# A change to a kernel

A Trainium2 kernel in Tile. Each change is traced through the code before it is run; then its result is given, and at the end why.

## The inputs

From the reference program:

~~~python
kernel_name = 'mk_conv_seq_d2_conv_nchw96_9faea7'
~~~

The reference program's inputs, by name, type and shape:

~~~text
x: float32 [32, 96, 56, 56]
L0_conv_w1: float32 [576, 96, 1, 1]
L0_conv_g1: float32 [576]
L0_conv_b1: float32 [576]
L0_conv_m1: float32 [576]
L0_conv_v1: float32 [576]
L0_conv_w2: float32 [576, 1, 3, 3]
L0_conv_g2: float32 [576]
L0_conv_b2: float32 [576]
L0_conv_m2: float32 [576]
L0_conv_v2: float32 [576]
L0_conv_se_w1: float32 [24, 576, 1, 1]
L0_conv_se_b1: float32 [24]
L0_conv_se_w2: float32 [576, 24, 1, 1]
L0_conv_se_b2: float32 [576]
L0_conv_w3: float32 [96, 576, 1, 1]
L0_conv_g3: float32 [96]
L0_conv_b3: float32 [96]
L0_conv_m3: float32 [96]
L0_conv_v3: float32 [96]
L1_conv_fdh_w: float32 [96, 1, 7, 1]
L1_conv_fdh_b: float32 [96]
L1_conv_fdw_w: float32 [96, 1, 1, 7]
L1_conv_fdw_b: float32 [96]
L1_conv_cp1_w: float32 [24, 288, 1, 1]
L1_conv_cp1_b: float32 [24]
L1_conv_cp2_w: float32 [96, 24, 1, 1]
L1_conv_cp2_b: float32 [96]
L1_conv_sdh_w: float32 [3, 1, 15, 1]
L1_conv_sdh_b: float32 [3]
L1_conv_sdw_w: float32 [3, 1, 1, 15]
L1_conv_sdw_b: float32 [3]
L1_conv_sr1_w: float32 [3, 1, 3, 3]
L1_conv_sr1_b: float32 [3]
L1_conv_sr2_w: float32 [1, 3, 1, 1]
L1_conv_sr2_b: float32 [1]
L1_conv_off_w: float32 [18, 101, 3, 3]
L1_conv_off_b: float32 [18]
L1_conv_dg1_w: float32 [50, 101, 3, 3]
L1_conv_dg1_b: float32 [50]
L1_conv_dg2_w: float32 [1, 50, 1, 1]
L1_conv_dg2_b: float32 [1]
L1_conv_base_w: float32 [96, 96, 3, 3]
L1_conv_base_b: float32 [96]
L1_conv_def_w: float32 [96, 96, 3, 3]
L1_conv_def_b: float32 [96]
L1_conv_bn_g: float32 [96]
L1_conv_bn_b: float32 [96]
~~~

## The kernel

This version passes the check below. Parts that the changes do not touch are left out, as marked.

~~~python
from contextlib import ExitStack
import concourse.bass as bass
import concourse.tile as tile
from concourse import mybir, bass_isa
from concourse._compat import with_exitstack
FP = mybir.dt.float32
I32 = mybir.dt.int32
AF = mybir.ActivationFunctionType
ALU = mybir.AluOpType
AX = mybir.AxisListType
PSUM = bass.MemoryType.PSUM
DRAM = bass.MemoryType.DRAM
MAGIC = 12582912.0
C, H, W = 96, 56, 56
HW = H * W
HID, RED = 576, 24
NCH = 5
RB = 8
NB = H // RB
NBW = RB * W
HP, WP = H + 2, W + 2
V = W // 2 + 1
UB = H // NB
CA = C + 5
CJ = CA + 3
NOFF, NTAP = 18, 9
TPE = 3, 1, 5
PD = 2
HY, WY = H + 2 * PD, W + 2 * PD
ER = 7
EW = ER * W
NBD = H // RB
BW = NBW
TS = 4
NTX = W // TS
NTH = NTX // 2
TP = TS * TS
GROUPS = ((0, 3),), ((3, 5), (5, 7))
REACH = PD
SB = TS + 2 * REACH
NS = SB * SB
KP = NTAP * TP
BC = 64
QC = 32
KA = 7
DMID = CA // 2
OFF0 = 64
MAUX = OFF0 + NOFF
MID = C // 4
PT = 2 * W
TQ = RB // 2
GP = 112
GT = BW // GP
NP = C // 2
NPB = 16
NE = 6
CG = 8
NG = C // 2 // CG
WX = 64
NQB = 8
KG = 3
AHEAD = 1
READY = 1
KS = 15
TAB = HP * WP
EPS = 1e-5
HH = H // 2
HB = HH * W
SPREAD = 0.45
UNITS = [(c, 0) for c in range(4)] + [(4, None)] + [(c, 1) for c in range(4)]
def fake_quant(nc, pool, w, parts, tag):
    flat = w if len(w.shape) == 2 else w.rearrange("p a b -> p (a b)")
    n = flat.shape[1]
    mx = pool.tile([parts, 1], FP, name=f"mx_{tag}")
    nc.vector.tensor_reduce(mx, flat, AX.X, ALU.max, apply_absolute_value=True)
    top = pool.tile([parts, 1], FP, name=f"top_{tag}")
    nc.gpsimd.partition_all_reduce(top, mx, parts, bass_isa.ReduceOp.absmax)
    r127 = 1.0 / 127.0
    q0 = pool.tile([parts, 1], FP, name=f"q0_{tag}")
    nc.vector.tensor_scalar(q0, top, r127, None, ALU.mult)
    rest = pool.tile([parts, 1], FP, name=f"rest_{tag}")
    nc.vector.scalar_tensor_tensor(rest, q0, -128.0, top, ALU.mult, ALU.add)
    nc.vector.tensor_tensor(rest, rest, q0, ALU.add)
    scale = pool.tile([parts, 1], FP, name=f"scale_{tag}")
    nc.vector.scalar_tensor_tensor(scale, rest, r127, q0, ALU.mult, ALU.add)
    inv = pool.tile([parts, 1], FP, name=f"inv_{tag}")
    nc.vector.reciprocal(inv, scale)
    q = pool.tile([parts, n], FP, name=f"q_{tag}")
# ... lines 89 to 92 left out
def bn_affine(nc, pool, g, b, m, v, tag):
    shape = list(g.shape)
    std = pool.tile(shape, FP, name=f"std_{tag}")
    nc.vector.tensor_scalar(std, v, EPS, None, ALU.add)
    nc.scalar.activation(std, std, AF.Sqrt)
    nc.vector.reciprocal(std, std)
    inv = pool.tile(shape, FP, name=f"bninv_{tag}")
    nc.vector.tensor_tensor(inv, g, std, ALU.mult)
    sh = pool.tile(shape, FP, name=f"bnsh_{tag}")
    nc.vector.tensor_tensor(sh, m, inv, ALU.mult)
    nc.vector.tensor_tensor(sh, b, sh, ALU.subtract)
    return inv, sh
def bank(p):
    return p["mm"].tile([128, 512], FP, name="mm")
def hidden_constants(tc, ctx, a, p):
    nc = tc.nc
    cp = ctx.enter_context(tc.tile_pool(name="l0c", bufs=1))
    w = p["w0"] = {}
    for name, shape in (("w1", [C, HID]), ("w2", [128, NCH, 9]), ("w3", [128, NCH, C])):
        w[name] = cp.tile(shape, FP, name=name)
        nc.sync.dma_start(w[name], a[name + "L"])
    for name in ("sew1", "seb1", "sew2", "seb2"):
        w[name] = cp.tile(list(a[name].shape), FP, name=name)
        nc.scalar.dma_start(w[name], a[name])
    for name, parts in (("w1", C), ("w2", 128), ("w3", 128)):
        with tc.tile_pool(name=f"fq{name}", bufs=1) as tp:
            fake_quant(nc, tp, w[name], parts, name)
    with tc.tile_pool(name="l0v", bufs=1) as tp:
        vec = tp.tile([128, 8, NCH], FP, name="vec")
        nc.scalar.dma_start(vec, a["hidvec"])
        vec3 = tp.tile([C, 4], FP, name="vec3")
        nc.scalar.dma_start(vec3, a["bn3"])
        for n, v in ((1, vec[:, :4]), (2, vec[:, 4:]), (3, vec3.unsqueeze(2))):
            inv, sh = bn_affine(nc, tp, v[:, 0], v[:, 1], v[:, 2], v[:, 3], n)
            for key, t in ((f"inv{n}", inv), (f"sh{n}", sh)):
                w[key] = cp.tile(list(t.shape), FP, name=key)
                nc.vector.tensor_copy(w[key], t)
    p["hp"] = [cp.tile([128, HH + 2, WP], FP, name=f"hp{i}") for i in range(2)]
# ... lines 131 to 133 left out
def expand(nc, p, xts, unit):
# ... lines 135 to 141 left out
    def piece(parts, row0, rows):
        pt = bank(p)
        for p0, hf in parts:
            r0 = row0 - 1 + hf
            nc.tensor.matmul(pt[p0 : p0 + w1.shape[1], : rows * W], w1, xts[hf][:, r0 * W : (r0 + rows) * W],
                             start=True, stop=True)
        lo = parts[0][0]
        hi = parts[-1][0] + w1.shape[1]
        nc.scalar.activation(h1[lo:hi, row0 : row0 + rows, 1 : 1 + W],
                             pt[lo:hi, : rows * W].rearrange("p (h w) -> p h w", h=rows), AF.Silu,
                             bias=sh[lo:hi], scale=inv[lo:hi])
    if half is None:
        nc.vector.memset(h1[:64, 0, :], 0.0)
        nc.vector.memset(h1[64:, HH + 1, :], 0.0)
# ... lines 156 to 167 left out
def diagonals(nc, p):
    v = p["vp"].tile([128, NTAP, NTH, 2, TP], FP, name="v")
    v = v.rearrange("p k t s n -> p (k t s n)")[:, : NCH * len(TPE) * 128].rearrange("p (c k m) -> p c k m", c=NCH, m=128)
    for ch in range(NCH):
        for i, k in enumerate(TPE):
            nc.scalar.mul(v[:, ch, i], p["w"]["ident"], p["w0"]["w2"][:, ch, k : k + 1])
    return v
def hidden(tc, p, x, xn, h2d, pooled, defer):
    nc = tc.nc
    w = p["w0"]
    def rows_of(x, half):
        xt = p["xt"].tile([C, (HH + 1) * W], FP, name="xt")
        r0 = half * (HH - 1)
        nc.sync.dma_start(xt, x[:, r0 : r0 + HH + 1].rearrange("c h w -> c (h w)"))
        return xt
    xts = p.pop("xts", None) or [rows_of(x, 0), rows_of(x, 1)]
    for _ in expand(nc, p, xts, UNITS[0]):
        yield
    def finish(u, acc):
        ch = UNITS[u][0]
        flat = acc.rearrange("p h w -> p (h w)")
        nc.scalar.activation(flat, flat, AF.Silu, bias=w["sh2"][:, ch : ch + 1], scale=w["inv2"][:, ch : ch + 1],
                             accum_out=pooled[:, u : u + 1])
        nc.scalar.dma_start(h2d[u], flat)
    before = None
    for u, (ch, half) in enumerate(UNITS):
        h1 = p["h1"]
        more = expand(nc, p, xts, UNITS[u + 1]) if u + 1 < len(UNITS) else iter(())
        if xn is not None and u in (5, 8):
            p.setdefault("xts", []).append(rows_of(xn, int(u == 8)))
        acc = p["acch"].tile([128, HH, W], FP, name="acch")
        rows_of_tap = lambda dy: (int(half == 0 and dy == 0), HH - int(half == 1 and dy == 2))
        diag = p.get("diag")
        taps = [k for k in (4, 0, 1, 2, 3, 5, 6, 7, 8) if diag is None or k not in TPE]
        parts = []
        if diag is not None:
            for r0 in range(0, HH, ER):
                pt = bank(p)[:, :EW].rearrange("p (h w) -> p h w", h=ER)
                for i, k in enumerate(TPE):
# ... lines 207 to 209 left out
                    nc.tensor.matmul(pt[:, lo - r0 : hi - r0], diag[:, ch, i], h1[:, dy + lo : dy + hi, dx : dx + W],
                                     start=(i == 0), stop=(i == len(TPE) - 1))
                parts.append((slice(r0, r0 + ER), pt))
            next(more, None)
            yield
        for n, k in enumerate(taps):
# ... lines 216 to 226 left out
            if n % 2:
                if n == 3 and before:
                    finish(u - 1, before)
                next(more, None)
                yield
        for _ in more:
            pass
        before = acc
    defer(lambda: finish(len(UNITS) - 1, before))
def sigmoid(nc, out, src, bias):
    nc.scalar.activation(out, src, AF.Tanh, bias=bias, scale=0.5)
    nc.vector.tensor_scalar(out, out, 0.5, 0.5, ALU.mult, ALU.add)
def squeeze(nc, p, pooled):
    w = p["w0"]
    p1 = p["acc"].tile([128, 512], FP, name="acc")
    for u, (ch, _) in enumerate(UNITS):
        nc.tensor.matmul(p1[:RED, 0:1], w["sew1"][:, ch], pooled[:, u : u + 1],
                         start=(u == 0), stop=(u == len(UNITS) - 1))
    s1 = p["sp"].tile([RED, 1], FP, name="s1")
# ... lines 246 to 249 left out
    s2 = p["sp"].tile([128, NCH], FP, name="s2")
# ... lines 251 to 253 left out
    w3s = p["w3s"].tile([128, NCH, C], FP, name="w3s")
# ... lines 255 to 257 left out
def project_loads(nc, p, h2d, q, half):
    u0, u1 = ((0, NCH - 1), (NCH - 1, len(UNITS)))[half]
    hq = p["hq"].tile([128, u1 - u0, EW], FP, name=f"hq{half}")
    nc.sync.dma_start(hq, h2d[u0:u1, :, q * EW : (q + 1) * EW].rearrange("u p n -> p u n"))
    return [(UNITS[u][0], hq[:, u - u0]) for u in range(u0, u1)]
def residual_load(nc, p, x, q):
    xr = p["xc"].tile([C, EW], FP, name="xc")
    nc.gpsimd.dma_start(xr, x[:, q * ER : (q + 1) * ER].rearrange("c h w -> c (h w)"))
    return xr
def project(nc, p, rows):
    w, w3s = p["w0"], p["w3scaled"]
    pts = []
    for half in range(2):
        pts.append(bank(p))
        mine = [(ch, hq) for ch, hq in rows[half] if ch < NCH - 1]
        for i, (ch, hq) in enumerate(mine):
# ... lines 274 to 276 left out
    (_, both), = [r for r in rows[1] if r[0] == NCH - 1]
# ... lines 278 to 281 left out
    for half in range(2):
        o = p["o"].tile([C, EW], FP, name="o")
        nc.scalar.activation(o, pts[half][:C, :EW], AF.Identity, bias=w["sh3"], scale=w["inv3"])
        outs.append(o)
    yield outs
def dft_mag(nc, p, src, gate=None):
    w = p["w"]
    hwc = src.rearrange("c (h w) -> h c w", h=H)
    s1 = p["s1p"].tile([2 * WX, NP, 2 * V], FP, name="s1")
    if gate is None:
        parts = p["sq"].tile([2 * WX, 2, NPB * V], FP, name="sq")[: 2 * H, :, : NG * W].rearrange("p k (g w) -> p k g w", g=NG)
    x2s = []
    def load(g):
        if g < NG:
            x2 = p["x2"][p["n_x2"] % len(p["x2"])]
            p["n_x2"] += 1
            for half in range(2):
                c0 = half * C // 2 + g * CG
                nc.sync.dma_start(x2[half * H : (half + 1) * H, :, :W], hwc[:, c0 : c0 + CG])
            x2s.append(x2)
    def weigh(g):
        if gate is not None and g < NG:
            nc.gpsimd.tensor_tensor(x2s[g][:, :, :W], x2s[g][:, :, :W], gate.unsqueeze(1).to_broadcast([2 * H, CG, W]), ALU.mult)
    def sums(g):
        sq = bank(p)[: 2 * H, : CG * W].rearrange("h (c w) -> h c w", c=CG)
        nc.scalar.activation(sq, x2s[g][:, :, :W], AF.Square)
        for k, t in enumerate((x2s[g][:, :, :W], sq)):
            nc.vector.tensor_reduce(parts[:, k, g], t.rearrange("h c w -> h w c"), AX.X, ALU.add)
    for g in range(3):
        load(g)
    for _ in range(2):
# ... lines 313 to 315 left out
    yield
    if gate is not None:
        yield
    for g in range(NG):
        pt = bank(p)
        for i in range(CG // 2):
            nc.tensor.matmul(pt[:, i * 4 * V : (i + 1) * 4 * V],
                             x2s[g][:, 2 * i : 2 * i + 2, :].rearrange("h c w -> h (c w)"), w["FU"],
                             start=True, stop=True)
        if gate is None:
            sums(g)
        weigh(g + 2)
# ... lines 328 to 331 left out
    if gate is None:
        p["sums"] = p["sp"].tile([2 * H, 2, W], FP, name="sums")
# ... lines 334 to 337 left out
    for q0 in range(0, NP // 2, NQB):
        sq = p["sq"].tile([2 * WX, 2, 2, n], FP, name="sq")
# ... lines 340 to 354 left out
def resized_spectrum(nc, p, mag, name, scale=None):
    m2 = p["sp"].tile([2 * WX, V], FP, name=f"m_{name}")
    if scale is not None:
        nc.vector.tensor_tensor(mag, mag, scale.unsqueeze(2).to_broadcast([2 * WX, NP, V]), ALU.mult)
    nc.vector.tensor_reduce(m2, mag.rearrange("p q u -> p u q"), AX.X, ALU.add)
    yield
    pf = p["acc"].tile([128, 512], FP, name="acc")
    nc.tensor.matmul(pf[:V, : 2 * W], m2, p["w"]["RT2"], start=True, stop=True)
    rs = p["sp"].tile([V, 2, W], FP, name=name)
    nc.scalar.copy(rs.rearrange("p m w -> p (m w)"), pf[:V, : 2 * W])
    p["resized"] = rs
    yield
def attend(tc, p, b, x, h2d, pooled, x1, given=False):
    nc = tc.nc
    w = p["w"]
    if not given:
        NQ = HH // ER
# ... lines 372 to 374 left out
        for _ in range(2):
            yield
        for q in range(NQ):
            at = q, q + NQ
            xrs = [residual_load(nc, p, x, k) for k in at]
            outs = project(nc, p, rows)
            next(outs)
            yield
            if q + 1 < NQ:
                first = project_loads(nc, p, h2d, q + 1, 0)
            yield
            os = next(outs)
            if q + 1 < NQ:
                rows = [first, project_loads(nc, p, h2d, q + 1, 1)]
# ... lines 389 to 396 left out
    s3 = p["sp"].tile([H, 2, W], FP, name="s3")
    pm = p["acc"].tile([128, 512], FP, name="acc")
# ... lines 399 to 404 left out
    mas = p["sp"].tile([2 * WX, 2, NP], FP, name="mas")
    edge = p["sp"].tile([2 * WX, NP, NE], FP, name="edge")
# ... lines 407 to 409 left out
    for m in range(2):
        we = p["sp"].tile([2 * WX, NP, NE], FP, name="we")
        nc.vector.tensor_tensor(we, edge, w["wa"][:, m], ALU.mult)
        nc.vector.tensor_reduce(mas[:, m], we, AX.X, ALU.add)
    qs = p["sp"].tile([2 * WX, 2, 3, NP], FP, name="qs")
# ... lines 415 to 418 left out
    pc = p["acc"].tile([128, 512], FP, name="acc")
    for k in range(3):
        nc.tensor.matmul(pc[:NP, 8 + 2 * k : 10 + 2 * k], qs[:, 0, k], w["two"], start=True, stop=True)
    g = p["sp"].tile([NP, 3, 2], FP, name="g")
# ... lines 423 to 427 left out
    c1 = p["sp"].tile([2 * MID, 1], FP, name="c1")
# ... lines 429 to 431 left out
    c2 = p["sp"].tile([2 * MID, 2 * WX], FP, name="c2")
    nc.vector.tensor_scalar(c2, w["twoT"], c1, None, ALU.mult)
    ca = p["ca"].tile([C, 1], FP, name="ca")
# ... lines 435 to 438 left out
    cx = p["sp"].tile([2 * WX, NP], FP, name="cx")
# ... lines 440 to 442 left out
    p1 = p["acc"].tile([128, 512], FP, name="acc")
    t1 = p["sp"].tile([W, 3, H], FP, name="t1")
# ... lines 445 to 453 left out
    p2 = p["acc"].tile([128, 512], FP, name="acc")
# ... lines 455 to 459 left out
    p3 = p["acc"].tile([128, 512], FP, name="acc")
    r = p["sp"].tile([H, 3, W], FP, name="r")
# ... lines 462 to 466 left out
    sa = p["sp"].tile([H, W], FP, name="sa")
    nc.vector.tensor_scalar(sa, r[:, 0], w["sr2_w"](0, H), None, ALU.mult)
    for m in (1, 2):
        nc.vector.scalar_tensor_tensor(sa, r[:, m], w["sr2_w"](m, H), sa, ALU.mult, ALU.add)
    p4 = p["acc"].tile([128, 512], FP, name="acc")
    nc.tensor.matmul(p4[: 2 * H, :W], w["dup"], sa, start=True, stop=True)
    sa = p["sp"].tile([2 * H, W], FP, name="sa2")
    sigmoid(nc, sa, p4[: 2 * H, :W], w["half"]("sr2_b", 2 * H))
    yield
    sad = p["dp"].tile([1, HW], FP, name="sad")
    nc.gpsimd.dma_start(sad.rearrange("o (h w) -> (o h) w", h=H), sa[:H])
    p["sa", b] = sad
    yield
    yield from dft_mag(nc, p, x1, sa)
    yield
    yield from resized_spectrum(nc, p, p["magnitude"], "fy", cx)
    fy = p["resized"]
    pz = p["acc"].tile([128, 512], FP, name="acc")
    for m in range(2):
        nc.tensor.matmul(pz[:H, H : H + W], w["rows2"][:, m], fy[:, m], start=(m == 0), stop=(m == 1))
    fq = p["sp"].tile([H, W], FP, name="fq")
    nc.scalar.copy(fq, pz[:H, H : H + W])
    yield
    fqd = p["dp"].tile([1, H, W], FP, name="fqd")
    nc.gpsimd.dma_start(fqd.rearrange("o h w -> (o h) w"), fq)
    p["fq", b] = fqd
def load_rows(nc, p, yp, b, x1, r0, r1):
    rows = yp[:C, PD + r0 : PD + r1, PD : PD + W]
    nc.sync.dma_start(rows, x1.rearrange("c (h w) -> c h w", h=H)[:, r0:r1])
    sab = p["q2"].tile([C, RB, W], FP, name="sab")[:, : r1 - r0]
    nc.gpsimd.dma_start(sab, p["sa", b].rearrange("o (h w) -> o h w", h=H)[:, r0:r1].to_broadcast([C, r1 - r0, W]))
    return rows, sab
def attend_rows(nc, p, b, rows, sab):
    nc.vector.scalar_tensor_tensor(rows, rows, p["ca", b], sab, ALU.mult, ALU.mult)
def load_freq(nc, p, yp, b, r0, r1):
    nc.sync.dma_start(yp[CA - 1 : CA, PD + r0 : PD + r1, PD : PD + W], p["fq", b][:, r0:r1])
def conv3(nc, out, weights, yp, channels, j):
    view = out.rearrange("p (h w) -> p h w", h=RB)
    for k in range(NTAP):
        dy, dx = divmod(k, 3)
        r0 = j * RB + dy + PD - 1
        nc.tensor.matmul(view, weights[:, k], yp[:channels, r0 : r0 + RB, dx + PD - 1 : dx + PD - 1 + W],
                         start=(k == 0), stop=(k == NTAP - 1))
def aux_conv(nc, p, yp, j):
    w = p["w"]
    pa = bank(p)
    conv3(nc, pa[:MAUX, :BW], w["aux"], yp, CA, j)
    hid = p["hid"].tile([DMID, BW], FP, name="hid")
    nc.scalar.activation(hid, pa[:DMID, :BW], AF.Relu, bias=w["dg1b"])
    return hid, pa[OFF0 : OFF0 + NOFF, :BW]
def joint_conv(nc, p, yp, j, hid):
    w = p["w"]
    pa = bank(p)
    conv3(nc, pa[:, :BW], w["joint"], yp, CJ, j)
    nc.scalar.activation(hid, pa[:DMID, :BW], AF.Relu, bias=w["dg1b"][:DMID])
    yb = p["yb"].tile([C, BW], FP, name="yb")
    yield yb, pa[OFF0 : OFF0 + NOFF, :BW]
    nc.scalar.activation(yb[BC:], pa[OFF0 + QC :, :BW], AF.Identity, bias=w["cv"]("base_b")[BC:])
    pb = bank(p)
    for k in range(NTAP):
        dy, dx = divmod(k, 3)
        r0 = j * RB + dy + PD - 1
        nc.tensor.matmul(pb[k % 2 * BC : (k % 2 + 1) * BC, :BW].rearrange("p (h w) -> p h w", h=RB), w["base"][:, k],
                         yp[:C, r0 : r0 + RB, dx + PD - 1 : dx + PD - 1 + W], start=(k < 2), stop=(k > NTAP - 3))
    yield
    nc.scalar.activation(yb[:BC], pb[:BC, :BW], AF.Identity, bias=w["cv"]("base_b")[:BC])
    yield
    nc.vector.tensor_tensor(yb[:BC], yb[:BC], pb[BC:, :BW], ALU.add)
def offsets(nc, p, yp, j, top, hid, ybs, hds):
    w = p["w"]
    joint = joint_conv(nc, p, yp, j, hid)
    yb, pa = next(joint)
    ybs.append(yb)
    at = p["off"].tile([NOFF, NTX, 2, TP], FP, name="at")
    for s in range(2):
        nc.vector.tensor_copy(at[:, :, s].rearrange("o t (r c) -> o t r c", r=TS),
                              pa[:, s * BW // 2 : (s + 1) * BW // 2].rearrange("o (r t c) -> o t r c", r=TS, t=NTX))
    yield
    od = p["dp"].tile([NTX, 2, NOFF, TP], FP, name="od")
    nc.gpsimd.dma_start(od.rearrange("t s o p -> o (t s) p"), at.rearrange("o t s p -> o (t s) p"))
    yield
    next(joint)
    yield
    next(joint)
    yield
    next(joint, None)
    nc.vector.tensor_reduce(top, at.rearrange("o t s p -> o (t s p)"), AX.X, ALU.max, apply_absolute_value=True)
    for _ in range(4):
        yield
    ht = p["ht"].tile([SB * NTX, 4, KP], FP, name="ht")
    src = od.rearrange("t s o p -> t (s o p)").unsqueeze(0).to_broadcast([SB, NTX, 4 * KP])
    nc.sync.dma_start(ht.rearrange("q n k -> q (n k)"), src)
    for _ in range(6):
        yield
    p["tc"].keep_in_program_order(nc.scalar.activation(ht, ht, AF.Abs, bias=w["blk"]))
    nc.scalar.activation(ht, ht, AF.Relu, bias=w["one"], scale=-1.0)
    yield
    hd = p["dp"].tile([4, SB, NTX, KP], FP, name="hd")
    nc.scalar.dma_start(hd.rearrange("x i t n -> (i t) x n"), ht)
    hds.append(hd)
def weights_load(nc, p, hd, h):
    src = hd.rearrange("n i t k -> n i (t k)")[:, :, h * NTH * KP : (h + 1) * NTH * KP]
    wc = p["wc"].tile([2 * NS, NTH * KP], FP, name="wc")
    wr = p["wr"].tile([2 * NS, NTH * KP], FP, name="wr")
    for s in range(2):
        ps = slice(s * NS, (s + 1) * NS)
        nc.sync.dma_start(wc[ps], src[2 * s].unsqueeze(0).to_broadcast([SB, SB, NTH * KP]))
        nc.sync.dma_start(wr[ps], src[2 * s + 1].unsqueeze(1).to_broadcast([SB, SB, NTH * KP]))
    return wc, wr
def weights(nc, wc, wr):
    nc.vector.tensor_tensor(wc, wc, wr, ALU.mult)
    return wc
def block_channels(nc, p, yp, j, h):
    yt = p["yt"].tile([2 * NS, NTH, C], FP, name="yt")
    yb = p["ybl"].tile([C, NTH, 2, SB, SB], FP, name="ybl")
    src = yp[:C, j * RB : j * RB + SB, h * NTH * TS : h * NTH * TS + SB]
    for s in range(2):
        blocks = bass.AP(src.tensor, src.offset + s * TS * WY, [src.ap[0], [TS, NTH], [WY, SB], [1, SB]])
        nc.gpsimd.tensor_copy(yb[:, :, s], blocks)
    for lo, hi in ((0, 4), (4, NTH)):
        pt = bank(p)
        for t in range(lo, hi):
            nc.tensor.transpose(pt[:, (t - lo) * C : (t - lo + 1) * C], yb[:, t].rearrange("c s r x -> c (s r x)"),
                                p["w"]["ident"][:C, :C])
        nc.scalar.copy(yt[:, lo:hi].rearrange("p t c -> p (t c)"), pt[:, : (hi - lo) * C])
    return yt
def sample_tiles(nc, p, yt, s, v, group):
    pts = [(bank(p), bank(p)) for _ in group]
    for (lo, hi), pt in zip(group, pts):
        for t in range(lo, hi):
            for k in range(2):
                ps = slice(k * NS, (k + 1) * NS)
                nc.tensor.matmul(pt[k][:C, (t - lo) * KP : (t - lo + 1) * KP], yt[ps, t], s[ps, t * KP : (t + 1) * KP],
                                 start=True, stop=True)
    for (lo, hi), pt in zip(group, pts):
        for k in range(2):
            nc.scalar.copy(v[:C, :, lo:hi, k].rearrange("c k t p -> c t k p"),
                           pt[k][:C, : (hi - lo) * KP].rearrange("c (t k p) -> c t k p", t=hi - lo, k=NTAP))
def pack(nc, v):
    for i in range(3):
        nc.scalar.copy(v[C:, 1 + 2 * i : 3 + 2 * i], v[i * QC : (i + 1) * QC, KA:])
def deform(nc, p, pd, v, h):
    out = pd[:C, :BW].rearrange("c (q w) -> c q w", q=RB)[:, :, h * W // 2 : (h + 1) * W // 2]
    for k in range(KA):
        ks = slice(0, 128 if k else C)
        nc.tensor.matmul(out.rearrange("c q (t x) -> c t q x", x=TS), p["w"]["def"][ks, k],
                         v[ks, k].rearrange("c t s (r x) -> c t (s r) x", r=TS),
                         start=(k == 0), stop=(k == KA - 1))
def gate_of(nc, p, hid):
    pg = bank(p)
    nc.tensor.matmul(pg[:C, :BW], p["w"]["dg2"], hid, start=True, stop=True)
    return gate_from(nc, p, pg)
def gate_from(nc, p, pg):
    gate = p["q1"].tile([C, BW], FP, name="gate")
    nc.scalar.activation(gate, pg[:C, :BW], AF.Tanh, bias=p["w"]["half"]("dg2_b", C), scale=0.5)
    return gate
def gates_of(nc, p, hid):
    pgs = bank(p), bank(p)
    for i, pg in enumerate(pgs):
        ps = slice(i * NS, i * NS + DMID)
        nc.tensor.matmul(pg[:C, :BW], p["w"]["dg2p"][ps], hid[ps], start=True, stop=True)
    return [gate_from(nc, p, pg) for pg in pgs]
def base_conv(nc, p, j, yp):
    pb = bank(p)
    conv3(nc, pb[:C, :BW], p["w"]["base"], yp, C, j)
    yb = p["q1"].tile([C, BW], FP, name="yb")
    nc.scalar.activation(yb, pb[:C, :BW], AF.Identity, bias=p["w"]["cv"]("base_b"))
    return yb
def combine(nc, p, j, pd, yb, gate, st):
    z = p["q2"].tile([C, BW], FP, name="z")
    nc.vector.scalar_tensor_tensor(z, pd[:C, :BW], p["w"]["cv"]("def_b"), yb, ALU.add, ALU.subtract)
    nc.vector.scalar_tensor_tensor(z, gate, 1.0, z, ALU.add, ALU.mult)
    nc.vector.scalar_tensor_tensor(z, z, 0.5, yb, ALU.mult, ALU.add)
    nc.vector.bn_stats(st[:, j], z)
    return z
def constants(tc, ctx, a, p, gather=False):
    nc = tc.nc
    cp = ctx.enter_context(tc.tile_pool(name="l1c", bufs=1))
    w = p["w"] = {}
    p["cp"] = cp
    def load(name, key=None, bcast=None):
        src = a[name]
        shape = list(src.shape)
        if bcast:
            shape[0] = bcast
            src = src.to_broadcast(shape)
        t = cp.tile(shape, FP, name=f"c_{name}")
        nc.scalar.dma_start(t, src)
        w[key or name] = t
        return t
    load("ident")
    load("halves2")
    w["fold"], w["dup"] = w["halves2"][:, :H], w["halves2"][:H]
    for name in ("FU", "GV", "RT2", "two", "rows2"):
        load(name)
    if gather:
        load("baseW", "base")
        load("auxW", "aux")
    else:
        load("base0W", "base")
        load("jointW", "joint")
    load("defW" if gather else "def7", "def")
    load("cp1")
    for name in ("cp2", "cp2X", "twoT"):
        load(name)
    load("cp2bX")
    load("dg1b")
    load("blk")
    if gather:
        load("grid")
# ... lines 677 to 684 left out
    hv = cp.tile([2 * H, 3], FP, name="halves")
# ... lines 686 to 690 left out
    w["dg2"] = cp.tile([DMID, C], FP, name="dg2r")
    nc.vector.tensor_copy(w["dg2"], dg2.to_broadcast([DMID, C]))
    if not gather:
        w["dg2p"] = cp.tile([2 * NS, C], FP, name="dg2p")
        for i in range(2):
            nc.sync.dma_start(w["dg2p"][i * NS : i * NS + DMID], w["dg2"])
    w["one"] = cp.tile([NTX * SB, 1], FP, name="one")
    nc.gpsimd.memset(w["one"], 1.0)
    w["eps6"] = cp.tile([128, 1], FP, name="eps6")
    nc.gpsimd.memset(w["eps6"], 1e-6)
    wa = cp.tile([2 * WX, 2, NP, NE], FP, name="wa")
    wb = cp.tile([2 * WX, 2, 3, NP], FP, name="wb")
    gb = cp.tile([C, 3], FP, name="gbias")
    with tc.tile_pool(name="l1w", bufs=1) as wp:
        def temp(name, bcast=None):
            src = a[name]
            shape = [bcast or src.shape[0]] + list(src.shape[1:])
            t = wp.tile(shape, FP, name=f"t_{name}")
            nc.scalar.dma_start(t, src.to_broadcast(shape) if bcast else src)
            return t
        ap, bp, fdh, fdw = temp("apad", 2 * WX), temp("bpad"), temp("fdhX"), temp("fdwX")
        ta = wp.tile([2 * WX, NP, NE], FP, name="ta")
        tb = wp.tile([2 * WX, 3, NP], FP, name="tb")
# ... lines 714 to 725 left out
        for k in range(3):
            j7 = wp.tile([C, 7], FP, name="j7")
# ... lines 728 to 730 left out
        pr = p["acc"].tile([128, 512], FP, name="acc")
        for k in range(3):
            nc.tensor.matmul(pr[: 2 * MID, 0:1], cpw[:, k], gb[:, k : k + 1], start=(k == 0), stop=(k == 2))
        w["cp1b"] = cp.tile([2 * MID, 1], FP, name="cp1bias")
        nc.vector.tensor_tensor(w["cp1b"], pr[: 2 * MID, 0:1], cb, ALU.add)
    w["wa"], w["wb"] = wa, wb
    thT = cp.tile([H, 3, H], FP, name="thT")
    twT = cp.tile([W, 3, W], FP, name="twT")
    tv = cp.tile([H, 3, 3, H], FP, name="tv")
    thM = cp.tile([V, H], FP, name="thM")
    with tc.tile_pool(name="l1b", bufs=1) as wp:
        shift, mirror = (wp.tile(list(a[k].shape), FP, name=k) for k in ("shift", "mirror"))
        nc.scalar.dma_start(shift, a["shift"])
        nc.scalar.dma_start(mirror, a["mirror"])
        def band(out, key, taps, of=shift, rows=H):
            for n, (i, s) in enumerate(taps):
                if n == 0:
                    nc.vector.tensor_scalar(out, of[:, s : s + H], w[key](i, rows), None, ALU.mult)
                else:
                    nc.vector.scalar_tensor_tensor(out, of[:, s : s + H], w[key](i, rows), out, ALU.mult, ALU.add)
# ... lines 751 to 757 left out
def padded(nc, p, a, images):
    cp = p["cp"]
    yps = [cp.tile([CJ, HY, WY], FP, name=f"yp{i}") for i in range(images)]
# ... lines 761 to 764 left out
    p["x2"], p["n_x2"] = [cp.tile([2 * H, CG, WX], FP, name=f"x2_{i}") for i in range(3)], 0
    for t in p["x2"]:
        nc.gpsimd.memset(t, 0.0)
    p["s4"] = [cp.tile([H, 3, WP], FP, name=f"s4_{i}") for i in range(2)]
    for t in p["s4"]:
        nc.gpsimd.memset(t, 0.0)
    return yps
def pools(tc, ctx, p, space, sizes):
    for name, bufs in sizes:
        kw = {"space": space} if space else {}
        p[name] = ctx.enter_context(tc.tile_pool(name=f"l1{name}", bufs=bufs, **kw))
def layers(tc, a, dp, x1d, zd, stats, far):
    nc = tc.nc
    B = x1d.shape[0]
    with ExitStack() as ctx:
        p = {"tc": tc, "dp": ctx.enter_context(tc.tile_pool(name="l1d", bufs=3, space=DRAM))}
# ... lines 781 to 784 left out
        top = p["cp"].tile([NOFF, NBD + 1], FP, name="top")
        nc.gpsimd.memset(top, 0.0)
        pools(tc, ctx, p, None, (("xt", 2), ("acch", 2), ("pl", 2), ("w3s", 1), ("hq", 1), ("o", 2),
                                 ("ca", 2), ("s1p", 1), ("xc", 2), ("sp", 1), ("sq", 1), ("q1", 3), ("q2", 2), ("hid", 2), ("yb", 4),
                                 ("off", 1), ("st", 2), ("ht", 1), ("wc", READY + AHEAD + 1), ("wr", AHEAD + 1), ("yt", 2), ("ybl", 1),
                                 ("vp", 2)))
        def first(b):
            if b >= B:
                return iter(())
            h2d = p["dp"].tile([len(UNITS), 128, HB], FP, name="h2d")
            pooled = p["pl"].tile([128, len(UNITS)], FP, name="pooled")
            held[b] = h2d, pooled
            return hidden(tc, p, a["x"][b], a["x"][b + 1] if b + 1 < B else None, h2d, pooled, lambda end: later.append((slot + 3, end)))
        def second(b):
            if b >= B:
                return iter(())
            h2d, pooled = held.pop(b)
            return attend(tc, p, b, a["x"][b], h2d, pooled, x1d[b])
        streams, later = [], []
        slot = 0
        def flush():
            while later:
                later.pop(0)[1]()
        held = {}
        count = lambda it: sum(1 for _ in it)
        p["diag"] = diagonals(nc, p)
        n_first = count(first(0))
        flush()
        n_second = n_ahead = 0
        ahead = first(1)
        due = 0.0
        def beside(steps):
            nonlocal due, n_ahead
            for _ in steps:
                due += SPREAD
                while n_ahead < due:
                    n_ahead += 1
                    next(ahead, None)
                yield
        for _ in beside(second(0)):
            n_second += 1
        slots = NBD * (NTX + 3)
        turn = NBD - 2
        def start(b, length):
            streams[:] = [[second(b + 1), 0, n_second, slot + 3, slot + length - 8],
                          [first(b + 2), 0, n_first, slot, slot + length]]
        def pump():
            nonlocal slot
            slot += 1
            for st in streams:
                due = st[2] * min(1.0, (slot - st[3]) / (st[4] - st[3]))
                while st[1] < due:
                    st[1] += 1
                    next(st[0], None)
            later.sort(key=lambda e: e[0])
            while later and later[0][0] <= slot:
                later.pop(0)[1]()
        def drain():
            for st in streams:
                for _ in st[0]:
                    pass
        filled = {}
        def refill(b, upto):
            upto = min(H, upto)
            r = filled.get(("y", b), 0)
            while ("sa", b) in p and r < upto:
                r1 = min(upto, r + RB)
                args = load_rows(nc, p, yp, b, x1d[b], r, r1)
                later.append((slot + 4, lambda args=args: attend_rows(nc, p, b, *args)))
                r = filled["y", b] = r1
            r = filled.get(("fq", b), 0)
            if ("fq", b) in p and r < upto:
                load_freq(nc, p, yp, b, r, upto)
                filled["fq", b] = upto
        def store(b, j, z):
            nc.gpsimd.dma_start(zd[b][:, j * BW : (j + 1) * BW], z)
        def join(n, pd, gate, st):
            b, j = bands[n]
            z = combine(nc, p, j, pd, ybs[n], gate, st)
            later.append((slot + 7, lambda: store(b, j, z)))
            if j == NBD - 1:
                nc.vector.bn_aggr(stats[:, b], st)
        def end_half(n, h, v, gate, st):
            if h == 0:
                pds[n] = p["pd"].tile([128, 512], FP, name="pd")
            deform(nc, p, pds[n], v, h)
            if h:
                pd = pds.pop(n)
                later.append((slot + 2, lambda: join(n, pd, gate, st)))
        ends, pds = [], {}
        def fill():
            for r in range(RB, H + 1, RB):
                refill(0, r)
                flush()
                yield
        for _ in beside(fill()):
            pass
        bands = [(b, j) for b in range(B) for j in range(NBD)]
        hids, gates, ybs, hds, ready = [], [], [], [], []
        def find(n):
            if n % 2 == 0:
                hids.append(p["hid"].tile([2 * NS, BW], FP, name="hid"))
            hid = hids[n // 2][n % 2 * NS : n % 2 * NS + DMID]
            return offsets(nc, p, yp, bands[n][1], top[:, n % NBD : n % NBD + 1], hid, ybs, hds)
        for n in range(2):
            for _ in beside(find(n)):
                pass
        for _ in ahead:
            pass
        flush()
        p.pop("diag")
        n_loads = 0
        loads = []
        def prepare(upto):
            nonlocal n_loads
            while n_loads < min(upto, 2 * len(hds)):
                n, m = divmod(n_loads, 2)
                loads.append(weights_load(nc, p, hds[n], m))
                n_loads += 1
        prepare(READY + AHEAD)
        for _ in range(READY):
            ready.append(weights(nc, *loads.pop(0)))
        yts = [block_channels(nc, p, yp, 0, 0)]
        start(0, turn * (NTX + 2))
        for n, (b, j) in enumerate(bands):
            if j == 0:
                st = p["st"].tile([C, NBD, 6], FP, name="st")
            if j == turn:
                drain()
                refill(b + 1, j * RB - PD)
                flush()
                start(b + 1, slots)
            more = find(n + 2) if n + 2 < len(bands) else iter(())
            next(more, None)
            for h in range(2):
                v = p["vp"].tile([128, NTAP, NTH, 2, TP], FP, name="v")
                prepare(2 * n + h + READY + AHEAD)
                s = ready.pop(0)
                yt = yts.pop(0)
                for i, group in enumerate(GROUPS):
                    sample_tiles(nc, p, yt, s, v, group)
                    for _ in range(group[0][0], group[-1][1]):
                        next(more, None)
                        pump()
                    if i == 0:
                        for end in ends:
                            end()
                        ends.clear()
                        if h == 1 and n + 1 < len(bands):
                            yts.append(block_channels(nc, p, yp, bands[n + 1][1], 0))
                        ready.extend(weights(nc, *ws) for ws in loads[:1])
                        del loads[:1]
                        if h == 0:
                            yts.append(block_channels(nc, p, yp, j, 1))
                pack(nc, v)
                if h == 0:
                    if n % 2 == 0:
                        gates.extend(gates_of(nc, p, hids[n // 2]))
                    gate = gates.pop(0)
                ends.append(lambda n=n, h=h, v=v, gate=gate, st=st: end_half(n, h, v, gate, st))
            for _ in more:
                pass
            pump()
            pump()
            pump()
            if b + 1 < B:
                refill(b + 1, (j + 1) * RB - PD if j < NBD - 1 else H)
            if j == NBD - 1:
                nc.vector.tensor_reduce(top[:, NBD:], top, AX.X, ALU.max)
        for end in ends:
            end()
        flush()
        every = p["cp"].tile([NOFF, 1], FP, name="every")
        nc.gpsimd.partition_all_reduce(every, top[:, NBD:], NOFF, bass_isa.ReduceOp.max)
        nc.vector.tensor_scalar(far, every, (SB - 1) / 2, None, ALU.is_gt)
def locate(nc, p, yp, j):
    w = p["w"]
    hid, pa = aux_conv(nc, p, yp, j)
    off = p["off"].tile([NOFF, BW], FP, name="off")
    nc.scalar.copy(off, pa)
    po = bank(p)
    for t in range(GT):
        nc.tensor.transpose(po[:GP, t * NOFF : (t + 1) * NOFF], off[:, t * GP : (t + 1) * GP],
                            w["ident"][:NOFF, :NOFF])
    px = p["ix"].tile([GP, GT, NTAP, 2], FP, name="px")
    nc.vector.tensor_tensor(
        px.rearrange("p t k x -> p t x k"), po[:GP, : GT * NOFF].rearrange("p (t x k) -> p t x k", t=GT, x=2),
        w["offb"].rearrange("p (x k) -> p x k", x=2).unsqueeze(1).to_broadcast([GP, GT, 2, NTAP]), ALU.add)
    nc.vector.tensor_tensor(
        px, px, w["grid"][:, j * GT : (j + 1) * GT].unsqueeze(2).to_broadcast([GP, GT, NTAP, 2]), ALU.add)
    pxf = px.rearrange("p t k x -> p (t k x)")
    nc.vector.tensor_scalar(pxf, pxf, -1.0, float(H), ALU.max, ALU.min)
    fl = p["ix"].tile([GP, GT * NTAP * 2], FP, name="fl")
    nc.vector.tensor_scalar(fl, pxf, MAGIC, MAGIC, ALU.add, ALU.subtract)
    up = p["ix"].tile([GP, GT * NTAP * 2], FP, name="up")
    nc.vector.tensor_tensor(up, fl, pxf, ALU.is_gt)
    nc.vector.tensor_tensor(fl, fl, up, ALU.subtract)
    wxy = p["ix"].tile([GP, GT * NTAP, 2, 2], FP, name="wxy")
    wf = wxy.rearrange("p n x f -> p (n x) f")
    nc.vector.tensor_tensor(wf[:, :, 1], pxf, fl, ALU.subtract)
    nc.vector.tensor_scalar(wf[:, :, 0], wf[:, :, 1], -1.0, 1.0, ALU.mult, ALU.add)
    wq = p["ix"].tile([GP, GT * NTAP, 2, 2], FP, name="wq")
    nc.vector.tensor_tensor(
        wq, wxy[:, :, 1, :].unsqueeze(3).to_broadcast([GP, GT * NTAP, 2, 2]),
        wxy[:, :, 0, :].unsqueeze(2).to_broadcast([GP, GT * NTAP, 2, 2]), ALU.mult)
    flv = fl.rearrange("p (n x) -> p n x", x=2)
    fi = p["ix"].tile([GP, GT * NTAP], FP, name="fi")
    nc.vector.scalar_tensor_tensor(fi, flv[:, :, 1], float(WP), flv[:, :, 0], ALU.mult, ALU.add)
    idx = p["ix"].tile([GP, GT * NTAP], I32, name="idx")
    nc.vector.tensor_scalar(idx, fi, float(WP + 1), None, ALU.add)
    return hid, wq, idx
def sample_table(nc, p, table, wq, idx, v, t):
    w = p["w"]
    sm = p["smp"].tile([GP, NTAP, C], FP, name="sm")
    for k0 in range(0, NTAP, KG):
        gt = p["gp"].tile([GP, KG, 4 * C], FP, name="gt")
        n0 = t * NTAP + k0
        for k in range(KG):
            nc.gpsimd.indirect_dma_start(
                out=gt[:, k, :], out_offset=None, in_=table,
                in_offset=bass.IndirectOffsetOnAxis(ap=idx[:, n0 + k : n0 + k + 1], axis=0))
        g4 = gt.rearrange("p k (f c) -> p (k f) c", f=4)
        wt = wq.rearrange("p n a f -> p (n a f)")[:, n0 * 4 : (n0 + KG) * 4]
        nc.vector.tensor_tensor(g4, g4, wt.unsqueeze(2).to_broadcast([GP, KG * 4, C]), ALU.mult)
        nc.vector.tensor_tensor(gt[:, :, : 2 * C], gt[:, :, : 2 * C], gt[:, :, 2 * C :], ALU.add)
        nc.vector.tensor_tensor(sm[:, k0 : k0 + KG], gt[:, :, :C], gt[:, :, C : 2 * C], ALU.add)
        pt = bank(p)
        for k in range(KG):
            nc.tensor.transpose(pt[:C, k * GP : (k + 1) * GP], sm[:, k0 + k], w["ident"][:GP, :GP])
        nc.scalar.copy(v[:, k0 : k0 + KG, t * GP : (t + 1) * GP],
                       pt[:C, : KG * GP].rearrange("c (k n) -> c k n", k=KG))
def attend_table(nc, p, yp, table, x1, q):
    cols = slice(q * NBW, (q + 1) * NBW)
    sab = p["q2"].tile([C, NBW], FP, name="sabq")
    nc.sync.dma_start(sab, p["sa", 0][:, cols].to_broadcast([C, NBW]))
    yq = p["xc"].tile([C, NBW], FP, name="xc")
    nc.sync.dma_start(yq, x1[:, cols])
    nc.vector.scalar_tensor_tensor(yq, yq, p["ca", 0], sab, ALU.mult, ALU.mult)
    nc.scalar.copy(yp[:C, PD + q * RB : PD + (q + 1) * RB, PD : PD + W], yq.rearrange("c (h w) -> c h w", h=RB))
    tab = table.rearrange("(r c) (k o) -> r c k o", r=HP, k=4)
    pt = bank(p)
    for t in range(TQ):
        nc.tensor.transpose(pt[:PT, t * C : (t + 1) * C], yq[:, t * PT : (t + 1) * PT], p["w"]["ident"][:C, :C])
    yt = p["q2"].tile([PT, TQ, C], FP, name="yt")
    nc.scalar.copy(yt.rearrange("p t c -> p (t c)"), pt[:PT, : TQ * C])
    for k in range(4):
        dr, dc = divmod(k, 2)
        for r2 in range(2):
            r0 = q * RB + r2 + 1 - dr
            nc.scalar.dma_start(
                tab[r0 : r0 + RB - 1 : 2, 1 - dc : 1 - dc + W, k, :].rearrange("t w c -> w t c"),
                yt[r2 * W : (r2 + 1) * W])
def gather_block(tc, a, dp, x1d, zd, stats):
    nc = tc.nc
    B = x1d.shape[0]
    sd = dp.tile([B, C, 2], FP, name="sd")
    with ExitStack() as ctx:
        p = {"dp": ctx.enter_context(tc.tile_pool(name="l1d", bufs=1, space=DRAM))}
# ... lines 1043 to 1045 left out
        table = dp.tile([TAB, 4 * C], FP, name="table")
        with tc.tile_pool(name="l1z", bufs=1) as zp:
            zt = zp.tile([116, TAB * C // 116], FP, name="zt")
# ... lines 1049 to 1054 left out
        with tc.For_i(0, B, 1) as b:
            st = p["sp"].tile([C, NBD, 6], FP, name="st")
            zo = p["dp"].tile([C, HW], FP, name="zo")
            xi = p["dp"].tile([C, HW], FP, name="xi")
# ... lines 1059 to 1064 left out
            for j in range(NBD):
                hid, wq, idx = locate(nc, p, yp, j)
                v = p["vp"].tile([C, NTAP, BW], FP, name="v")
# ... lines 1068 to 1074 left out
            mv = p["sp"].tile([C, 2], FP, name="mv")
# ... lines 1076 to 1079 left out
def normalise(tc, a, dp, x1s, zds, stats, out):
    nc = tc.nc
    NQ, QW = 3, HW // 4
    flat = lambda t: t.rearrange("c n -> (c n)").rearrange("(p m) -> p m", p=128)
    with tc.tile_pool(name="nc", bufs=1) as cp, tc.tile_pool(name="np", bufs=4) as tp:
        cv = cp.tile([C, len(CV)], FP, name="cv")
        nc.sync.dma_start(cv, a["cvec"])
        mv = cp.tile([C, 2], FP, name="mv")
        B = len(x1s)
        nc.vector.tensor_reduce(mv, stats.rearrange("c b s -> c s b"), AX.X, ALU.add)
        nc.vector.tensor_scalar(mv, mv, 1.0 / B, None, ALU.mult)
        apart = cp.tile([C, B], FP, name="apart")
        nc.vector.tensor_scalar(apart, stats[:, :, 0], mv[:, 0:1], None, ALU.subtract)
        spread = cp.tile([C, 1], FP, name="spread")
        nc.vector.scalar_tensor_tensor(apart, apart, 1.0 / B, apart, ALU.mult, ALU.mult, accum_out=spread)
        nc.vector.tensor_tensor(mv[:, 1:2], mv[:, 1:2], spread, ALU.add)
        col = lambda k: cv[:, CV.index(k) : CV.index(k) + 1]
        inv, sh = bn_affine(nc, cp, col("bn_g"), col("bn_b"), mv[:, 0:1], mv[:, 1:2], "z")
        four = cp.tile([C, 2, 4], FP, name="four")
        for k, v in enumerate((inv, sh)):
            nc.vector.tensor_copy(four[:, k], v.to_broadcast([C, 4]))
        fd = dp.tile([2, C, 4], FP, name="fd")
        nc.sync.dma_start(fd.rearrange("k c i -> c k i"), four)
        qv = cp.tile([128, 2, NQ], FP, name="qv")
        nc.sync.dma_start(qv, fd.rearrange("k c i -> k (c i)").rearrange("k (p j) -> p k j", p=128))
        for b in range(B):
            zt = tp.tile([128, NQ * QW], FP, name="zt")
            nc.sync.dma_start(zt, flat(zds[b]))
            xt = tp.tile([128, NQ * QW], FP, name="xt")
# ... lines 1109 to 1115 left out
CV = ("fdh_b", "fdw_b", "cp2_b", "base_b", "def_b", "bn_g", "bn_b")
SV = (("sdh_w", 45), ("sdw_w", 45), ("sr1_w", 27), ("sdh_b", 3), ("sdw_b", 3), ("sr1_b", 3), ("sr2_w", 3),
      ("sr2_b", 1), ("dg2_b", 1))
@with_exitstack
def body(ctx, tc, a, out):
    nc = tc.nc
    B = a["x"].shape[0]
    dp = ctx.enter_context(tc.tile_pool(name="dram", bufs=1, space=DRAM))
    x1d = dp.tile([B, C, HW], FP, name="x1d")
    zd = dp.tile([B, C, HW], FP, name="zd")
    keep = ctx.enter_context(tc.tile_pool(name="keep", bufs=1))
    stats = keep.tile([C, B, 2], FP, name="stats")
    far = keep.tile([NOFF, 1], I32, name="far")
# ... lines 1129 to 1134 left out
def _arrays(inp):
    import numpy as np
    f = np.float32
    def chunks(v):
        t = np.concatenate([v, v[HID - 64 :]])
        return np.ascontiguousarray(np.moveaxis(t.reshape((NCH, 128) + v.shape[1:]), 0, 1))
    l0 = {k[len("L0_conv_"):]: np.asarray(v) for k, v in inp.items() if k.startswith("L0_conv_")}
    A = {"x": np.ascontiguousarray(inp["x"])}
# ... lines 1143 to 1216 left out
    pairs = lambda v: np.repeat(v.reshape(C, 7)[order], WX, 0)
    A["fdhX"], A["fdwX"] = (np.ascontiguousarray(pairs(A.pop(k) if k == "fdh" else A[k])) for k in ("fdh", "fdw"))
    shift = np.zeros((H, H + KS - 1), f)
    shift[np.arange(H), np.arange(H) + KS // 2] = 1.0
# ... lines 1221 to 1223 left out
    RT = wt / wt.sum(0)
# ... lines 1225 to 1243 left out
    A["blk"] = (mid - np.arange(SB * NTX) // NTX).astype(f)[:, None]
    return A
def kernel(**inputs):
    import numpy as np
# ... lines 1248 to 1253 left out
    for name, v in arrays.items():
        feeds[f"in_{name}"] = v
        a[name] = nc.dram_tensor(f"in_{name}", v.shape, mybir.dt.from_np(v.dtype), kind="ExternalInput").ap()
    out = nc.dram_tensor("out_0", inputs["x"].shape, FP, kind="ExternalOutput").ap()
    with tile.TileContext(nc) as tc:
        body(tc, a, out)
    r = run(nc, [feeds], core_ids=[0])
    return r.results[0]["out_0"]
~~~

## The check

Each version is built for the chip and then run in the instruction-level simulator with its race detector on. The run must end, and the outputs must be finite and agree with the reference within bounds. A version can fail by a data race, a semaphore race, a deadlock, NaN or inf, wrong values, a read of memory that it has not written, or a refusal by the build. The simulator fills memory that was never written with NaN and refuses most reads of bytes that still belong to an earlier tile. Tile gives a tile its slot at its first write; tiles of one tag take their slots in the order in which the code first writes them, while other ready work may be reordered; a deadlock over slots is found when the kernel is built.

## Change 1, to the kernel above

~~~diff
--- before.py
+++ after.py
@@ -568,11 +568,13 @@
     src = hd.rearrange("n i t k -> n i (t k)")[:, :, h * NTH * KP : (h + 1) * NTH * KP]
     wc = p["wc"].tile([2 * NS, NTH * KP], FP, name="wc")
     wr = p["wr"].tile([2 * NS, NTH * KP], FP, name="wr")
+    yield wc, wr
     for s in range(2):
         ps = slice(s * NS, (s + 1) * NS)
         nc.sync.dma_start(wc[ps], src[2 * s].unsqueeze(0).to_broadcast([SB, SB, NTH * KP]))
+        yield
         nc.sync.dma_start(wr[ps], src[2 * s + 1].unsqueeze(1).to_broadcast([SB, SB, NTH * KP]))
-    return wc, wr
+        yield
 def weights(nc, wc, wr):
     nc.vector.tensor_tensor(wc, wc, wr, ALU.mult)
     return wc
@@ -894,14 +896,20 @@
         flush()
         p.pop("diag")
         n_loads = 0
-        loads = []
+        loads, spread = [], []
+        def spread_load(steps):
+            for _ in range(steps):
+                while spread and next(spread[0], spread) is spread:
+                    spread.pop(0)
         def prepare(upto):
             nonlocal n_loads
             while n_loads < min(upto, 2 * len(hds)):
                 n, m = divmod(n_loads, 2)
-                loads.append(weights_load(nc, p, hds[n], m))
+                spread.append(weights_load(nc, p, hds[n], m))
+                loads.append(next(spread[-1]))
                 n_loads += 1
         prepare(READY + AHEAD)
+        spread_load(8 * (READY + AHEAD))
         for _ in range(READY):
             ready.append(weights(nc, *loads.pop(0)))
         yts = [block_channels(nc, p, yp, 0, 0)]
@@ -918,12 +926,12 @@
             next(more, None)
             for h in range(2):
                 v = p["vp"].tile([128, NTAP, NTH, 2, TP], FP, name="v")
-                prepare(2 * n + h + READY + AHEAD)
                 s = ready.pop(0)
                 yt = yts.pop(0)
                 for i, group in enumerate(GROUPS):
                     sample_tiles(nc, p, yt, s, v, group)
                     for _ in range(group[0][0], group[-1][1]):
+                        spread_load(1)
                         next(more, None)
                         pump()
                     if i == 0:
@@ -932,8 +940,10 @@
                         ends.clear()
                         if h == 1 and n + 1 < len(bands):
                             yts.append(block_channels(nc, p, yp, bands[n + 1][1], 0))
+                        spread_load(4)
                         ready.extend(weights(nc, *ws) for ws in loads[:1])
                         del loads[:1]
+                        prepare(2 * n + h + 1 + READY + AHEAD)
                         if h == 0:
                             yts.append(block_channels(nc, p, yp, j, 1))
                 pack(nc, v)
~~~

### Trace

1. The hunks in order.
- Hunk 1: `weights_load` becomes a generator. It yields `wc, wr` before any DMA, then yields after each of its four `nc.sync.dma_start`. Touches tags `wc` (bufs `READY + AHEAD + 1` = 3) and `wr` (bufs `AHEAD + 1` = 2), and the DRAM tile `hd`.
- Hunk 2: adds the list `spread` and `spread_load`; `prepare` creates the generator and takes its first yield; `spread_load(8 * (READY + AHEAD))` = 16 steps before the first `weights`.
- Hunk 3: removes `prepare(2 * n + h + READY + AHEAD)` at the top of each half; adds `spread_load(1)` per tile step.
- Hunk 4: at `i == 0`, `spread_load(4)` before `weights`, and `prepare(2 * n + h + 1 + READY + AHEAD)` after it.
No shape, PSUM bank, engine or operand changes: the DMAs are the same four, traced at other points.

2. What `spread_load` does per step. `next(spread[0], spread)` returns `None` after issuing a DMA, so the `while` ends with one DMA. An exhausted generator returns the default `spread`, is popped, and the same step goes on to the next generator. Each step therefore issues one DMA while any is pending; exhaustion costs no step.

3. Prologue. Both `find(0)` and `find(1)` run to their end, so `len(hds)` = 2. `prepare(2)` creates L0 and L1. Sixteen steps cover their eight DMAs and empty `spread`. `weights` pops L0, whose `wc` and `wr` are written on both halves, 2·NS = 128 partitions with SB = 8, NS = 64. State: `ready` = [W0], `loads` = [L1], `n_loads` = 2.

4. Steps per half. NTX = 14, NTH = 7. `GROUPS[0]` = ((0,3),) gives `range(0, 3)`, three steps; `GROUPS[1]` gives `range(3, 7)`, four steps. Write m = 2n + h. At `i == 0`, `weights` takes L(m+1), then `prepare(m+3)` creates L(m+2) if `2 * len(hds)` > m+2. The four steps of group 1 issue its four DMAs. It is consumed at `i == 0` of half m+1, after a further three steps and `spread_load(4)`.

5. Is `hds` long enough when `prepare` runs? Count the yields of `offsets`: one after the copies, one after the `od` DMA, three around the `next(joint)` calls, then 4, 6 and 1: 16 yields, and `hds.append(hd)` runs on call 17. In band n, `more` gets 1 + 7 + 7 = 15 calls, and `for _ in more: pass` finishes it. So `len(hds)` = n+2 throughout band n and the cap is 2n+4.
- h = 0: `prepare(2n+3)`, under the cap; L(2n+2) reads `hds[n+1]`.
- h = 1: `prepare(2n+4)`, equal to the cap; L(2n+3) also reads `hds[n+1]`.
The cap never bites before the last band, so `ready.pop(0)` is never short.

6. By hand. n=0, h=0: pop W0; `weights` on L1, written in the prologue; L2 created, DMAs in group 1. n=0, h=1: pop W1; `weights` L2; L3 created from `hds[1]`, DMAs in group 1. n=1, h=0: pop W2; `weights` L3; L4 from `hds[2]`, appended at the end of band 0. Middle, n=6, h=1 (m=13): pop W13; `weights` L14; L15 from `hds[7]`, cap 16. Last band n = N−1, `len(hds)` = N, cap 2N: at h=0, `n_loads` is already 2N, `weights` takes L(2N−1), issued in group 1 of the previous half. At h=1 `loads[:1]` is empty and nothing pends. All 2N loads are consumed in order.

7. Can `weights` read a tile before its DMAs are traced? At most one generator is pending at any time, and four steps follow its creation in the same half. Even if those were absent, `spread_load(4)` directly ahead of `ready.extend(...)` would issue all four. Every read of `wc` and `wr` comes after both `ps` halves are written, and the tiles yielded are the same objects the DMAs write.

8. Slots of `wc`, three. L(m+2) is first written in group 1 of half m. Live then: W(m), read by `sample_tiles` of half m, and W(m+1), just weighted. The third slot held W(m−1), whose last readers are the group 1 matmuls of half m−1, already traced. The allocation waits only on earlier instructions.

9. Slots of `wr`, two. When wr(m+2) is first written, `weights` on L(m+1) is already traced, and wr(m) was last read in half m−1. One slot is free on earlier work alone. In the prologue wr0 and wr1 fill both; wr2 is written after `weights` of L0 and L1. First writes within each tag run 0, 1, 2, …, the same order as the reads that release them.

10. Compare with the removed call. The old `prepare(m+2)` at the top of half m issued L(m+1); the new code issues L(m+1) in group 1 of half m−1, roughly four steps earlier. No wait was attached to the removed line; Tile derives the dependencies from the accesses. Could the earlier DMA block the sync queue in a cycle? It waits for the wc(m−2) and wr(m−1) slots and for the write of `hd`, `nc.scalar.dma_start(hd..., ht)`, traced at the end of an earlier band. All depend only on instructions traced before it. Its new neighbours on the sync queue include the `ht` load, `load_rows`, `project_loads` and the `x2` loads; none of the work it waits for needs a later one of them.

11. The DRAM tag `hd`, pool `l1d` with bufs 3. hd(n+1) is read by L(2n+2) and L(2n+3), both fully issued within band n. hd(n+2) is first written at the end of band n, and the reads of hd(n−1) were traced in band n−2. In the prologue hd0's reads precede hd2's write. Lifetimes shrink slightly against the old order.

12. Ordering of the data. The load reads `hd` written by a scalar-queue DMA. The Trainium skill, "DMA: Bandwidth & Descriptors", states that a DMA reading what another wrote must wait on its completion semaphore; the write is traced before the read in step 5, so Tile records the dependency on the `hd` tile. The four DMAs write disjoint partition halves of two tiles. No transpose DMA and no manual semaphore is added. `keep_in_program_order` on the scalar activation is untouched, and its ordering against these loads is not set by printed lines. Pool sizes are unchanged, so no space sum is needed.

13. Weighing. No fault is certain on any schedule. The riskiest new access is `weights` reading `wc`/`wr` whose DMAs are now deferred behind a yield; `spread_load(4)` before `ready.extend(...)` closes it, backed by the four steps of group 1. The second risk, a slot deadlock from issuing loads earlier, closes on three `wc` slots and two `wr` slots. The forecast is that the version passes.

Verdict before the run: it passes the check (chance of passing: 91 in 100).

### Result

The version passed the check. It also gave the right result on a Trainium2 chip.

## Why change 1 passed

A near version read memory that it had not written, or went out of bounds:

~~~text
RuntimeError: Attempt to read data for sbuf tensor wr_2136 (id: 231) accessed memory that's potentially conflicting with
  - wr_1979 (line 570, id: 209)
~~~

From that version to this one:

~~~diff
--- before.py
+++ after.py
@@ -927,5 +927,4 @@
             for h in range(2):
                 v = p["vp"].tile([128, NTAP, NTH, 2, TP], FP, name="v")
-                prepare(2 * n + h + READY + AHEAD)
                 s = ready.pop(0)
                 yt = yts.pop(0)
@@ -942,6 +941,8 @@
                         if h == 1 and n + 1 < len(bands):
                             yts.append(block_channels(nc, p, yp, bands[n + 1][1], 0))
+                        spread_load(4)
                         ready.extend(weights(nc, *ws) for ws in loads[:1])
                         del loads[:1]
+                        prepare(2 * n + h + 1 + READY + AHEAD)
                         if h == 0:
                             yts.append(block_channels(nc, p, yp, j, 1))
~~~

The weakest place is `weights`. It reads all 128 partitions of `wc` and `wr`, while `weights_load` now yields the tiles before any DMA and needs four `spread_load` steps to fill them. The rule comes from the code: all four DMAs must be traced before `weights` is traced.

In the near version, `prepare(2 * n + h + READY + AHEAD)` created the load at the top of the half that consumes it. `GROUPS[0]` = `((0, 3),)` gives only three steps before `ready.extend(...)`. The DMAs go out as `wc`, `wr` for s = 0, then `wc`, `wr` for s = 1, so the fourth, `wr[ps]` on partitions 64 to 127, was still untraced. By count this first happens at n = 0, h = 1. `weights` read bytes of an earlier `wr` in the reused slot. The message names `wr_2136` against `wr_1979`; it names no partitions. The upper half follows from the count of steps in the printed code, and the message agrees in naming `wr`, the tile of the fourth DMA, and not `wc`.

Here `prepare(2 * n + h + 1 + READY + AHEAD)` creates the load half a band ahead, and the four steps of `GROUPS[1]` issue all four DMAs. `spread_load(4)` then finds no DMA left and is only a guard. By count either edit alone would do (not run). The run on the chip also gave the right result.

The trace in hindsight. Steps 4 and 7 decided it: four DMAs, four steps in group 1.

Step 5 is false in "three around the `next(joint)` calls" and "16 yields … call 17": there are two, so 15 yields, and `hds.append(hd)` runs on call 16. The band makes 15 calls, so the conclusion stands.

Step 7's "At most one generator is pending at any time" is false: the prologue has two.

Step 12's "not set by printed lines" is false: `ht` feeds `hd`, which the loads read.

Step 10's "none of the work it waits for needs a later one" rested partly on left-out lines of `attend` and `hidden`; the successful build settles the slot deadlock.

To carry over. When a load becomes a generator that hands out its tiles before its DMAs, count the steps traced between its creation and the first reader on every trip, and compare that count with the number of DMAs.
